# A change to a kernel

A Trainium2 kernel in raw Bass. Each change is traced through the code before it is run; then its result is given, and at the end why.

## The inputs

From the reference program:

~~~python
kernel_name = 'mk_flamingo_gated_d2_seqx_r4_f7f0a2'
~~~

The reference program's inputs, by name, type and shape:

~~~text
x: float32 [8, 256, 256]
ctx_1024: float32 [8, 120, 256]
mask_Bx1x1xS2_ff0: float32 [8, 1, 1, 120]
g_xattn: float32 [2]
g_ffn: float32 [2]
L0_xattn_Wq: float32 [256, 256]
L0_xattn_bq: float32 [256]
L0_xattn_Wk: float32 [256, 256]
L0_xattn_bk: float32 [256]
L0_xattn_Wv: float32 [256, 256]
L0_xattn_bv: float32 [256]
L0_xattn_Wo: float32 [256, 256]
L0_xattn_bo: float32 [256]
L0_ffn_router_w: float32 [256, 8]
L0_ffn_w_gate: float32 [8, 256, 688]
L0_ffn_w_up: float32 [8, 256, 688]
L0_ffn_w_down: float32 [8, 688, 256]
L1_xattn_Wq: float32 [256, 256]
L1_xattn_bq: float32 [256]
L1_xattn_Wk: float32 [256, 256]
L1_xattn_bk: float32 [256]
L1_xattn_Wv: float32 [256, 256]
L1_xattn_bv: float32 [256]
L1_xattn_Wo: float32 [256, 256]
L1_xattn_bo: float32 [256]
L1_ffn_router_w: float32 [8, 256]
L1_ffn_w1_all: float32 [8, 256, 256]
L1_ffn_w2_all: float32 [8, 256, 256]
~~~

## The kernel

This version passes the check below. Parts that the changes do not touch are left out, as marked.

~~~python
from contextlib import ExitStack
import concourse.bass as bass
from concourse import mybir
F32 = mybir.dt.float32
BF16 = mybir.dt.bfloat16
I32 = mybir.dt.int32
U32 = mybir.dt.uint32
ALU = mybir.AluOpType
ACT = mybir.ActivationFunctionType
X = mybir.AxisListType.X
P = 128
NEG = -1000000000.0
def need(eng, sem, value):
    if not isinstance(value, int) or value > 0:
        eng.wait_ge(sem, value)
def apart(eng, passed, *waits):
    for sem, v in waits:
        need(eng, sem, v)
    if any(not isinstance(v, int) for _, v in waits):
        eng.sem_inc(passed, 1)
def flamingo_kernel(nc, x, ctx_rows, mask, g_xattn, g_ffn, attn_w, attn_b, router_w, experts, out):
    NB, S, D = x.shape
    K = ctx_rows.shape[1]
    H = 16
    DH = D // H
    HP = P // DH
    KT = D // P
    NT = NB * S // P
    QT = S // P
# ... lines 30 to 32 left out
    TOPK = 2
    HID = [experts[0][0].shape[2], experts[1][0].shape[2]]
    KD = [-(-h // P) for h in HID]
    ROWS = NT * P * TOPK
    EARLY = 5
    N1 = -(-(EARLY * NT * P // NB * TOPK - NE * (P - 1)) // P)
    HALF = P // 2
    most = {x: min(NE, (ROWS // P - x) * P // (HALF + 1)) for x in range(ROWS // P - NE + 1, ROWS // P + 1)}
    FULL = min(f for f in range(ROWS // P) if all(2 * max(x - f, 0) + n <= NE for x, n in most.items()))
    BLOCKS = FULL + NE
# ... lines 43 to 46 left out
    DX = D + 2
    UPW = [2 * HID[0], HID[1]]
    EW = [KT * UPW[l] + KD[l] * D for l in range(2)]
    U3 = 3
    RING = 12
    NSEM = 6
    UX = (U3, RING)
    assert BLOCKS % RING == 0 and RING % NSEM == 0 and U3 < NSEM
    assert QT == 2 and KT == 2 and N1 < BLOCKS
    xs_dram = nc.dram_tensor("xs_dram", [NE * REGION + P, DX], F32, kind="Internal").ap()
    ys_dram = nc.dram_tensor("ys_dram", [ROWS + BLOCKS * P, D], F32, kind="Internal").ap()
    es = ExitStack()
    with es:
        def sb(name, shape, dt=F32):
            return es.enter_context(nc.sbuf_tensor(name, shape, dt))
        def sem(name):
            return es.enter_context(nc.semaphore(name))
        x_sb = sb("x_sb", [P, NT, D])
        w_all = sb("w_all", [P, NE * EW[0]])
        w_att = sb("w_att", [P, 4, KT, D])
# ... lines 67 to 71 left out
        bv = sb("bv", [P, D])
        bo = sb("bo", [P, D])
        bo_rows = sb("bo_rows", [P, D], BF16)
        gates = sb("gates", [P, 4])
        tg = sb("tg", [P, 4])
        mask3 = sb("mask3", [P, NB, K], BF16)
        mask_col = sb("mask_col", [P, NB])
        kv_at = (NE - 1) * EW[0]
        kT_all = w_all[:, kv_at:kv_at + NB * KT * K].rearrange("p (b m k) -> p b m k", b=NB, m=KT)
        v_early = sb("v_early", [P, 2, HP, 3, DH])
        v_late = w_all[:, kv_at + NB * KT * K:kv_at + NB * KT * K + (NB - 2) * HP * 3 * DH].rearrange(
# ... lines 83 to 85 left out
        ctx_sb = q_flat[:, 0:NB * D].rearrange("p (b d) -> p b d", b=NB)
        ctxT = w_all[:, (NE - 2) * EW[0]:(NE - 2) * EW[0] + KT * NB * K].rearrange("p (k b n) -> p k b n", k=KT, b=NB)
# ... lines 88 to 92 left out
        xn2 = sb("xn2", [P, 6, DX])
        share = sb("share", [P, 3968])
        probs = share[:, 0:2048].rearrange("p (h g j q) -> p h g j q", h=2, g=2, j=4)
        ctx_n = share[:, 3072:3328]
        mT = share[:, 3328:3392].bitcast(BF16)
        xn2T = share[:, 3456:3712].rearrange("p (k n) -> p k n", k=KT)
        xn1 = share[:, 2048:2560].rearrange("p (t d) -> p t d", t=QT)
        xn1T = share[:, 2560:3072].rearrange("p (k s) -> p k s", k=KT)
        act_sb = share[:, 0:688]
        h_sb = share[:, 688:1376]
# ... lines 103 to 108 stand in the diff
        ring_at = NE * EW[1] + NB * QT * TOPK * D
        y_ring = w_all[:, ring_at:ring_at + RING * D].rearrange("p (u d) -> p u d", u=RING)
        xg_ring = w_all[:, (NE - 3) * EW[0]:(NE - 3) * EW[0] + RING * DX].rearrange("p (u d) -> p u d", u=RING)
        assert ring_at + RING * D <= (NE - 3) * EW[0]
        xn2T_last = q_flat[:, 1280:1280 + KT * P].rearrange("p (k n) -> p k n", k=KT)
        zrow = q_flat[:, 2 * KT * 2 * S - DX:2 * KT * 2 * S]
        yg = w_all[:, NE * EW[1]:NE * EW[1] + NB * QT * TOPK * D].rearrange("p (b t k d) -> p b t k d", b=NB, t=QT, k=TOPK)
        mask_at = (NE - 3) * EW[0]
        mask_f = w_all[:, mask_at:mask_at + NB * K].rearrange("p (b k) -> p b k", b=NB)
        mask_hi = w_all[:, mask_at + NB * K:mask_at + NB * K + NB * K // 2].bitcast(BF16).rearrange("p (b k) -> p b k", b=NB)
        ctx_q = sb("ctx_q", [P, 2 * (2 * P + DH)])
        recT = sb("recT", [P, 2, 8])
        st1 = sb("st1", [P, 2, QT, 6])
        mv1 = sb("mv1", [P, 2, QT, 2])
        ve1 = sb("ve1", [P, 2, QT])
        rstd1 = sb("rstd1", [P, 2, QT])
        nm1 = sb("nm1", [P, 2, QT])
        st2 = sb("st2", [P, QT, 6])
        mv2 = sb("mv2", [P, QT, 2])
        ve2 = sb("ve2", [P, QT])
        rstd2 = sb("rstd2", [P, QT])
        nm2 = sb("nm2", [P, QT])
        full_e = share[:, 2048:2048 + NE * NT].rearrange("p (e t) -> p e t", e=NE)
        full_c = share[:, 2176:2176 + NE * NE].rearrange("p (e f) -> p e f", e=NE)
        full_j = share[:, 2240:2240 + N1 * NE].rearrange("p (j e) -> p j e", e=NE)
        full_n, full_at, full_u = (share[:, 2400 + n * NE:2400 + (n + 1) * NE] for n in range(3))
        full_x, full_t = (share[:, 2432 + n * N1:2432 + (n + 1) * N1] for n in range(2))
# ... lines 136 to 148 left out
        be = sb("be", [P, BLOCKS])
        tokid = sb("tokid", [P, NT])
        spare = sb("spare", [P, BLOCKS])
# ... lines 152 to 157 left out
        prod = sb("prod", [P, 2, TOPK, NE])
        idxf = sb("idxf", [P, 2, TOPK])
        top8 = sb("top8", [P, NT, 8])
        onehot = sb("onehot", [P, 2, TOPK, NE])
        maskb = sb("maskb", [P, 2, NE], BF16)
        cumb = sb("cumb", [P, NE], BF16)
        slotf = sb("slotf", [P, 2, TOPK])
        slot_now = sb("slot_now", [P, 2, 2, TOPK], I32)
        cnt = sb("cnt", [P, NE])
        pad_i = sb("pad_i", [P, NE], I32)
        xrow_i = sb("xrow_i", [P, BLOCKS], I32)
        woff_i = sb("woff_i", [P, BLOCKS], I32)
        srow_i = sb("srow_i", [P, NE], I32)
        zsum = sb("zsum", [P, NT])
        wcomb = sb("wcomb", [P, NT, TOPK])
# ... lines 173 to 178 left out
        sel_rows = sb("sel_rows", [P, 4, K], BF16)
# ... lines 180 to 191 left out
        mhalf = sb("mhalf", [P, QT])
        ps = es.enter_context(nc.psum_tensor("ps", [P, 8, 512], F32))
# ... lines 194 to 202 left out
        L_ctx = [sem(f"ctx_loaded{h}") for h in range(2)]
        L_exp = sem("experts_loaded")
        L_last = sem("last_expert_loaded")
        L_xg = [sem(f"block_loaded{u}") for u in range(NSEM)]
        D_y = [sem(f"block_stored{u}") for u in range(NSEM)]
# ... lines 208 to 213 stand in the diff
        C_sum = sem("part_rows_step")
        C_sel = sem("part_selectors_ready")
        C_mf = sem("mask_rows_zeroed")
        C_v = sem("consts_vector")
        C_a = sem("gates_ready")
# ... lines 219 to 223 left out
        p_k, p_xnT, p_q, p_v, p_ctx = (sem(n) for n in ("k_psum", "xn1T_psum", "q_psum", "v_psum", "ctxT_psum"))
# ... lines 225 to 230 left out
        a_k, a_xnT, a_q, a_ctx = (sem(n) for n in ("k_sb_ready", "xn1T_ready", "q_ready", "ctxT_ready"))
# ... lines 232 to 238 left out
        d_v = sem("values_ready")
# ... lines 240 to 257 left out
        b_x, b_up, b_h, b_hT, b_y = (sem(n) for n in ("blkT_psum", "up_psum", "h_used", "hT_psum", "y_psum"))
        e_x, e_act, e_hT, e_hTv, e_y, e_h = (sem(n) for n in ("blkT_ready", "act_ready", "hT_ready_a", "hT_ready_v", "y_ready", "h_ready"))
# ... lines 260 to 262 left out
        d_e0 = sem("first_experts_ready")
        d_xid = sem("block_tokens_read")
        g_dest = sem("block_rows_ready")
        block = es.enter_context(nc.Block())
        BANK_C = ((0, 1), (5, 7))
# ... lines 268 to 274 stand in the diff
            if G % NU == NU - 1:
                return ps[:, 5, KT * P:2 * KT * P] if G < NU else ps[:, 2, 0:KT * P]
            return ps[:, 6, 0:KT * P]
        LAST_LOGITS = ((7, 6, 3), (5, 5, 5))
        def rank_psum(B, n):
# ... lines 280 to 284 left out
        def run_blocks(l, step):
            for j in range(BLOCKS):
                step(j, j % U3, j == 0, j == BLOCKS - 1)
        J0 = (0, BLOCKS)
        def loads(l, j):
            n = [sum(1 if i < FULL else 2 for i in range(j % NSEM, z, NSEM)) for z in (BLOCKS, j + 1)]
            return n[0] * l + n[1]
        def stored(l, j):
            return D_y[j % NSEM], 16 * (BLOCKS // NSEM * l + j // NSEM + 1)
# ... lines 294 to 300 left out
        REST = HID[0] - (KD[0] - 1) * P
        LAST_K = HALF + REST
        DOWN = [[(c, c * P, P if c < KD[0] - 1 else LAST_K) for c in range(KD[0])],
                [(c, c * P, P) for c in range(KD[1])]]
        assert KD == [6, 2] and REST <= HALF and HID[1] == KD[1] * P
        WS0 = (4, BLOCKS)
        def by_weights(l, j):
            return WS0[l] <= j < FULL
# ... lines 309 to 314 stand in the diff
        stage_end = q_flat[:, 1008:1008 + KT * 3 * P].rearrange("p (k n) -> p k n", k=KT)
        assert 1008 + KT * 3 * P <= 2 * KT * 2 * S - DX
        def set_bank(j, n):
            return 3 * ((j - WS0[0]) % 2) + n
        def load_expert(eng, l, e, pace):
            loaded = L_last if l == 0 and e == NE - 1 else L_exp
            slot = w_all[:, bass.ds(e * EW[l], EW[l])]
            ups, down = experts[l][:-1], experts[l][-1]
# ... lines 323 to 327 left out
            dst = slot[:, KT * UPW[l]:EW[l]].rearrange("p (c n) -> p c n", c=KD[l])
            pace(2 if l == 0 else 1)
            if l == 0:
                eng.dma_start(dst[:, 0:KD[0] - 1, :], down[bass.ds(e, 1), 0:HID[0] - REST, :].rearrange(
                    "e (c p) n -> p (e c) n", p=P)).then_inc(loaded, 16)
                pace(3)
                eng.dma_start(dst[0:LAST_K, KD[0] - 1, :],
                              down[bass.ds(e, 1), HID[0] - LAST_K:HID[0], :].rearrange("e p n -> p (e n)")).then_inc(loaded, 16)
            else:
                eng.dma_start(dst, down[bass.ds(e, 1), :, :].rearrange("e (c p) n -> p (e c) n", p=P)).then_inc(loaded, 16)
# ... lines 338 to 343 left out
        def _(sp):
            xv = x.rearrange("b (t p) d -> p (b t) d", p=P)
            def load_att(l, i, s):
                sp.dma_start(w_att[:, i, :, :], attn_w[l][i].rearrange("(k p) n -> p k n", p=P)).then_inc(s, 16)
            def load_wo(l):
                for m in range(2):
                    sp.dma_start(w_att[64 * m:64 * m + 64, 3, :, :],
                                 attn_w[l][3][P * m:P * m + P, :].rearrange("(h r) n -> r h n", h=2)).then_inc(L_wo, 16)
            def load_ctx(h):
                sp.dma_start(ctx_sb[0:K, 4 * h:4 * h + 4, :],
# ... lines 354 to 360 left out
            sp.dma_start(bv[:, :], v_b.unsqueeze(0).to_broadcast([P, D])).then_inc(L_vr, 16)
# ... lines 362 to 364 left out
            sp.dma_start(bo[:, :], o_b.unsqueeze(0).to_broadcast([P, D])).then_inc(L_gates, 16)
# ... lines 366 to 372 left out
            for l in range(2):
                for e in range(NE - 1 if l == 0 else NE):
                    if l == 0 and e == NE - 2:
                        sp.wait_ge(p_k, 4)
                        sp.wait_ge(p_v, NB)
# ... lines 378 to 383 left out
                def load_block(j):
# ... lines 385 to 391 left out
                    n = P if j < FULL else HALF
                    sp.dma_start(block_x(l, j)[0:n, :], xs_dram[bass.ds(row, n), :]).then_inc(L_xg[j % NSEM], 16)
                    if j >= FULL:
                        row = sp.value_load(srow_i[0:1, j - FULL:j - FULL + 1], min_val=0, max_val=NE * REGION)
                        sp.dma_start(block_x(l, j)[HALF:P, :], xs_dram[bass.ds(row, HALF), :]).then_inc(L_xg[j % NSEM], 16)
# ... lines 397 to 422 left out
                if l == 0:
                    sp.dma_start(xs_dram[NE * REGION:NE * REGION + P, :], zrow).then_inc(D_pad, 16)
                    sp.dma_start(bv[:, :], v_b.unsqueeze(0).to_broadcast([P, D])).then_inc(L_b1, 16)
                    sp.dma_start(bo[:, :], o_b.unsqueeze(0).to_broadcast([P, D])).then_inc(L_b1, 16)
# ... lines 427 to 434 left out
                for j in range(FULL, BLOCKS):
# ... lines 436 to 439 left out
                        load_att(1, 1, L_wk)
                        load_att(1, 0, L_wq)
                        load_att(1, 2, L_wv)
                        load_wo(1)
# ... lines 444 to 450 stand in the diff
            ov = out.rearrange("b (t p) d -> p b t d", p=P)
            for b in range(NB):
                sp.wait_ge(d_comb, 2 * BY_V + 2 * (b + 1))
                sp.dma_start(ov[:, b, :, :], x_sb[:, 2 * b:2 * b + 2, :]).then_inc(D_out[b % 2], 16)
# ... lines 455 to 457 left out
        def _(g):
# ... lines 459 to 466 left out
            g.affine_select(out=hmask[:], in_=hmask[:], compare_op=ALU.is_ge, fill=0.0, base=0,
                            pattern=[[-DH, HP]], channel_multiplier=1).then_inc(C_g, 1)
# ... lines 469 to 471 left out
            g.affine_select(out=hmask[:], in_=hmask[:], compare_op=ALU.is_ge, fill=0.0, base=DH - 1,
                            pattern=[[DH, HP]], channel_multiplier=-1).then_inc(C_g, 1)
# ... lines 474 to 484 left out
            def late_consts():
# ... lines 486 to 495 left out
                ramp(thr_half[:], NT, HALF, HALF, 0).then_inc(C_g, 1)
                ramp(jrow[:], N1, 1, 0, 0).then_inc(C_g, 1)
                ramp(jrow_x[:], N1, P, -REGION, 0).then_inc(C_g, 1)
                ramp(tokid[:], NT, TOPK * P, 0, TOPK).then_inc(C_g, 1)
                ramp(spare[:], BLOCKS, P, ROWS, 1).then_inc(C_g, 1)
# ... lines 501 to 505 left out
            def part_consts():
# ... lines 507 to 514 left out
                g.tensor_copy(sel_rows[:, :, :], sel_sum[:, :].unsqueeze(2).to_broadcast([P, 4, K])).then_inc(C_sel, 1)
# ... lines 516 to 538 left out
            def token_numbers(B):
# ... lines 540 to 542 left out
                g.tensor_copy(xn2[:, s:s + 2, D], tokid[:, 2 * b:2 * b + 2]).then_inc(g_id, 1)
# ... lines 544 to 551 left out
            def store_block(l, j):
# ... lines 553 to 559 left out
                g.wait_ge(e_y, J + 1)
                g.indirect_dma_start(ys_dram, bass.IndirectOffsetOnAxis(ap=dest_i[:, w:w + 1], axis=0),
                                     block_y(l, j), None).then_inc(stored(l, j)[0], 16)
            for l in range(2):
# ... lines 564 to 600 left out
                def up_done(j, n):
                    g.wait_ge(b_up, 4 * j + n if l == 0 else 4 * BLOCKS + j + 1)
# ... lines 603 to 611 left out
                g.memset(zrow[:, D:D + 1], 1000000.0).then_inc(g_z, 1)
# ... lines 613 to 641 left out
        def _(a):
# ... lines 643 to 648 left out
            for g in range(4):
                a.dma_start(mask_f[Q4 * g:Q4 * g + 3, :, :], mask.unsqueeze(0).to_broadcast([3, NB, K])).then_inc(L_mask, 16)
            a.dma_start(mask_col[0:K, :], mask.rearrange("b k -> k b"), allow_slow_non_contiguous=True).then_inc(L_mcol, 16)
            a.wait_ge(C_id, 2)
            a.activation(first_act[:, :], ident[:, 0:1], ACT.Identity, scale=ident[:, 0:1])
            for l in range(2):
                def ctx_evac(h):
                    for k in range(KT):
                        a.wait_ge(p_ctx, 4 * l + 2 * h + k + 1)
                        a.copy(ctxT[:, k, 4 * h:4 * h + 4, :].rearrange("p b n -> p (b n)"),
                               ps[:, BANK_C[h][k], 0:4 * K]).then_inc(a_ctx, 1)
                def k_evac(h, m):
                    a.wait_ge(p_k, 4 * l + 2 * h + m + 1)
                    a.activation(kT_all[:, 4 * h:4 * h + 4, m, :], ps[:, BANK_K[l][h][m], 0:4 * K].rearrange("p (b n) -> p b n", b=4),
                                 ACT.Identity, bias=bk[:, l, m:m + 1]).then_inc(a_k, 1)
# ... lines 664 to 671 left out
                def xnT_evac(B, bank):
                    a.wait_ge(p_xnT, B + 1)
                    need(a, p_q, 2 * B)
                    a.copy(xn1T[:, :, :], ps[:, bank, :].rearrange("p (k n) -> p k n", k=KT)).then_inc(a_xnT, 1)
# ... lines 676 to 684 left out
                def max_evac(G):
                    a.wait_ge(p_m, G + 1)
                    need(a, p_e, G)
                    a.copy(mT, ps[:, 0, 0:P]).then_inc(a_m, 1)
                def exp(G, h):
# ... lines 690 to 694 left out
                    if l == 0:
                        a.activation(dst, src, ACT.Exp, bias=mask_col[0:K, b:b + 1]).then_inc(a_e[h], 1)
# ... lines 697 to 711 left out
                def weigh(b, k):
                    a.wait_ge(D_gl[b], 16)
# ... lines 714 to 778 left out
                def stage_weights(j, part, off):
                    src = w_all[:, bass.ds(off - EW[0], KT * UPW[0])].rearrange("p (k g n) -> p k g n", k=KT, g=2)
                    first = j == WS0[0]
                    if part == 0:
                        a.wait_ge(*((p_o, NU) if first else (b_up, 4 * (j - 1) + 1)))
                        a.copy(stage_gate[:, :, :], src[:, :, 0, 0:4 * P]).then_inc(a_stage, 1)
                    if part == 1:
                        a.wait_ge(*((p_o, NU) if first else (b_up, 4 * (j - 1) + 2)))
                        a.copy(stage_up[:, :, :], src[:, :, 1, 0:4 * P]).then_inc(a_stage, 1)
                    if part == 2:
                        a.wait_ge(*((p_lg, NU) if first else (b_up, 4 * (j - 1) + 4)))
                        for k in range(KT):
                            end = stage_end[:, k, :]
                            a.copy(end.rearrange("p (g n) -> p g n", g=3)[:, 0:3:2, :], src[:, k, :, 4 * P:5 * P])
                            i = a.copy(end[:, P:2 * P].rearrange("p (g n) -> p g n", g=2)[:, :, 0:REST], src[:, k, :, 5 * P:5 * P + REST])
# ... lines 794 to 798 left out
                def gates_by_weights(j):
                    more = j + 1 < FULL
                    if more:
                        off = stage_offset(j + 1)
# ... lines 803 to 805 left out
                    if more:
                        stage_weights(j + 1, 0, off)
                        stage_weights(j + 1, 1, off)
# ... lines 809 to 813 left out
                    a.activation(act_w[HALF:LAST_K, 5 * P:6 * P], ps[0:REST, set_bank(j, 2), P:2 * P],
                                 ACT.Silu).then_inc(e_act, 1)
                    if more:
                        stage_weights(j + 1, 2, off)
                def gates_by_tokens(j):
                    for q in range(2):
                        a.wait_ge(b_up, 4 * j + 2 * q + 1)
                        need(a, e_h, 2 * j - 1 + q)
                        a.activation(act_sb[:, 344 * q:344 * q + 344], ps[:, 2 * q, 0:344], ACT.Silu).then_inc(e_act, 1)
# ... lines 823 to 830 stand in the diff
                    else:
                        gates_by_tokens(j)
                    if j + 1 == WS0[0]:
                        off = stage_offset(j + 1)
                        for part in range(3):
                            stage_weights(j + 1, part, off)
                    if first:
# ... lines 838 to 840 left out
                    if last:
                        top_exp()
                def hT_evac(j):
                    a.wait_ge(b_hT, 2 * OLD0 + by_tokens(1, j) + 1)
                    need(a, b_y, BLOCKS + j - 1)
                    a.copy(hT[:, KD[1] * (j % 2):KD[1] * (j % 2) + KD[1], :],
                           ps[:, 4, 0:HID[1]].rearrange("p (c n) -> p c n", c=KD[1])).then_inc(e_hT, 1)
                def y_evac(j):
                    a.wait_ge(b_y, BLOCKS + j + 1)
                    if j >= RING:
                        a.wait_ge(*stored(1, j - RING))
                    a.copy(block_y(1, j), ps[:, 6, 0:D]).then_inc(e_y, 1)
                def blk1(j, u, first, last):
                    a.wait_ge(b_up, 4 * BLOCKS + j + 1)
                    a.wait_ge(e_h, 2 * BLOCKS + j - 1)
# ... lines 856 to 858 left out
                    if j >= 2:
                        y_evac(j - 2)
# ... lines 861 to 870 left out
                    if last:
                        hT_evac(j)
                        y_evac(j - 1)
                        y_evac(j)
                run_blocks(l, (blk0, blk1)[l])
        @block.vector
        def _(v):
# ... lines 878 to 891 left out
            def split_mask(piece):
                a, z = ((0, 2), (2, 4), (4, NB))[piece]
                part_f, part_hi, at_ = mask_f[:, a:z, :], mask_hi[:, a:z, :], 6 * piece
# ... lines 895 to 898 left out
                v.wait_ge(d_m, at_ + 1)
                for part in range(1, 3):
                    v.tensor_copy(part_hi, part_f).then_inc(d_m, 1)
                    v.wait_ge(d_m, at_ + 2 * part)
                    v.scalar_tensor_tensor(out=part_f, in0=part_hi, scalar=mk[:, 1:2] if part == 1 else sel[:, 2:3], in1=part_f,
                                           op0=ALU.mult, op1=ALU.add).then_inc(d_m, 1)
                    v.wait_ge(d_m, at_ + 2 * part + 1)
# ... lines 906 to 916 left out
            for l in range(2):
                def ln1_stats(B):
# ... lines 919 to 921 left out
                    need(v, a_xn1, B - 1)
                    for t in range(2):
                        v.bn_stats(st1[:, f, t, :], x_sb[:, 2 * b + t, :]).then_inc(d_st1, 1)
                    for t in range(2):
# ... lines 926 to 944 stand in the diff
                    need(v, d_part, 2 * G)
                    need(v, p_m, G)
                    v.tensor_reduce(m_part[:, 2 * h:2 * h + 2, 0:4],
                                    ps[:, 2 * h:2 * h + 2, 0:4 * K].rearrange("p g (j k) -> p g j k", j=4), X,
# ... lines 949 to 955 left out
                def divide(G):
# ... lines 957 to 960 left out
                    v.reciprocal(recT[:, :, :], ctx_q[:, DH:4 * P - DH].rearrange("p (e r) -> p e r", e=2)[:, :, 0:7 * Q4 + 1:Q4]
                                 ).then_inc(d_rec, 1)
                    v.wait_ge(d_rec, G + 1)
                    v.tensor_tensor(ctx_n.rearrange("p (n e d) -> p e n d", n=8, e=2),
                                    ctx_q[:, :].rearrange("p (e r) -> p e r", e=2)[:, :, 0:8 * Q4].rearrange(
                                        "p e (n c) -> p e n c", n=8)[:, :, :, 0:DH],
                                    recT[:, :, :].unsqueeze(3).to_broadcast([P, 2, 8, DH]), ALU.mult).then_inc(d_cn, 1)
                    v.wait_ge(d_cn, G + 1)
                    need(v, p_o, G - 1)
                    v.transpose(cT[:, G % 2, :, :].rearrange("p k q -> p (k q)"), ctx_n).then_inc(d_c, 1)
                def residual(G):
# ... lines 972 to 979 left out
                    need(v, a_xn2, G - 1)
                    v.bn_aggr(mv2[:, qt, :], st2[:, qt, :]).then_inc(d_mv2, 1)
                def logits_copy(G, bank):
                    v.wait_ge(p_lg, G + 1)
                    need(v, d_mask, G // 2)
                    v.tensor_copy(logits[:, G % 2, :], ps[:, bank, 2 * P:2 * P + NE]).then_inc(d_lg, 1)
                def route1(B):
# ... lines 987 to 995 left out
                    v.tensor_copy(idxf[:, :, :], idx8[:, :, 0:TOPK]).then_inc(d_r1, 1)
                    s = (NU * l + 2 * b) % 6
                    v.tensor_scalar(xn2[:, s:s + 2, D + 1], idx8[:, :, 0], 1.0, None, ALU.add).then_inc(d_e0, 1)
# ... lines 999 to 1001 left out
                    v.tensor_tensor(oh, iota8[:, :].unsqueeze(1).unsqueeze(1).to_broadcast([P, 2, TOPK, NE]),
                                    idxf[:, :, :].unsqueeze(3).to_broadcast([P, 2, TOPK, NE]), ALU.is_equal).then_inc(d_r1, 1)
# ... lines 1004 to 1014 left out
                def slots(B):
                    v.wait_ge(d_rk, B + 1)
                    v.tensor_tensor(prod[:, :, :, :], onehot[:, :, :, :],
                                    rk[:, :, :].unsqueeze(2).to_broadcast([P, 2, TOPK, NE]), ALU.mult).then_inc(d_r2, 1)
# ... lines 1019 to 1067 left out
                def x_evac(j):
# ... lines 1069 to 1073 left out
                    need(v, g_dest, J - RING + 1)
                    v.scalar_tensor_tensor(out=xid[:, w:w + 1], in0=rows[:, D + 1:D + 2], scalar=be[:, j:j + 1],
                                           in1=rows[:, D:D + 1], op0=ALU.not_equal, op1=ALU.add).then_inc(d_xid, 1)
                    need(v, b_up, 4 * j if l == 0 else 4 * BLOCKS + j)
                    v.tensor_copy(xgT[:, :, :], ps[:, 2 if j == 0 else 7, 0:KT * P].rearrange("p (k n) -> p k n", k=KT)).then_inc(e_x, 1)
                B0, G0 = NB * l, NU * l
                if l == 0:
# ... lines 1081 to 1085 left out
                    values(B0, 6)
                else:
                    query_bias(1)
                    v.wait_ge(L_b1, 32)
                    split_bias(1)
                    combine(0, 0)
# ... lines 1092 to 1103 stand in the diff
                if l == 0:
# ... lines 1105 to 1113 stand in the diff
                    if u + 1 < NU:
                        row_max(G + 1, 0)
                        row_max(G + 1, 1)
                        split_max(G + 1)
                    if u >= 1:
# ... lines 1119 to 1147 left out
                    if l == 0 and u in FILL_V:
                        values(B0 + FILL_V[u], 5)
# ... lines 1150 to 1152 left out
                def list_rest(part):
# ... lines 1154 to 1157 left out
                    if part == 0:
                        v.wait_ge(d_cnt, 2 * l + 2)
                        need(v, d_l2, F)
# ... lines 1161 to 1241 left out
                    if part == 10:
                        v.wait_ge(d_l2, F + 30)
                        v.tensor_reduce(be[:, FULL:BLOCKS], cmp_h, X, ALU.add).then_inc(d_l2, 1)
# ... lines 1245 to 1249 left out
                    if part == 11:
# ... lines 1251 to 1256 left out
                        v.tensor_scalar(be[HALF:P, FULL:BLOCKS], iota8[HALF:P, :], 1.0, None, ALU.add).then_inc(d_l2, 1)
# ... lines 1258 to 1278 left out
                def y_evac(j):
                    v.wait_ge(b_y, j + 1)
                    if j >= U3:
                        v.wait_ge(*stored(0, j - U3))
                    if j == 0:
                        v.wait_ge(d_c, NU)
                    v.tensor_copy(block_y(0, j), ps[:, 6, 0:D]).then_inc(e_y, 1)
# ... lines 1286 to 1335 left out
                def by_weights0(j):
# ... lines 1337 to 1339 left out
                    v.wait_ge(b_y, j)
                    v.tensor_tensor(hT[:, 0:4, :], act_w[:, 0:4 * P].rearrange("p (c n) -> p c n", c=4),
# ... lines 1342 to 1344 left out
                    v.tensor_tensor(hT[:, 4, :], act_w[:, 4 * P:5 * P], ps[:, set_bank(j, 2), 2 * P:3 * P], ALU.mult)
                    v.tensor_tensor(hT[HALF:LAST_K, 5, :], act_w[HALF:LAST_K, 5 * P:6 * P], ps[HALF:LAST_K, set_bank(j, 2), P:2 * P],
                                    ALU.mult).then_inc(e_h, 1)
                    y_evac(j - 1)
                    beside0(j)
                def blk0(j, u, first, last):
# ... lines 1351 to 1353 left out
                    if first:
# ... lines 1355 to 1358 left out
                    for q in range(2):
                        v.wait_ge(e_act, 2 * j + q + 1)
                        v.wait_ge(b_up, 4 * j + 2 * q + 2)
                        need(v, b_hT, 2 * by_tokens(0, j))
                        v.tensor_tensor(h_sb[:, 344 * q:344 * q + 344], act_sb[:, 344 * q:344 * q + 344],
                                        ps[:, 2 * q + 1, 0:344], ALU.mult).then_inc(e_h, 1)
                    if first:
# ... lines 1366 to 1380 stand in the diff
                    if not last:
                        if j + 1 == N1:
                            v.wait_ge(d_l2, LIST2 + 17)
                        if j + 1 == FULL:
                            v.wait_ge(d_l2, 2 * LIST2)
                        x_evac(j + 1)
                    v.wait_ge(e_act, 2 * BLOCKS + j + 1)
# ... lines 1388 to 1396 left out
        def _(t):
            t.wait_ge(C_id, 2)
            for l in range(2):
                def ctx_t(h):
                    t.wait_ge(L_ctx[h], 16 * l + 16)
                    for k in range(KT):
                        for b in range(4 * h, 4 * h + 4):
                            i = t.transpose(ps[:, BANK_C[h][k], (b % 4) * K:(b % 4 + 1) * K], ctx_sb[0:K, b, k * P:(k + 1) * P],
                                            ident[0:K, 0:K])
                        i.then_inc(p_ctx, 1)
                def k_proj(h, m):
                    t.wait_ge(a_ctx, 4 * l + 2 * h + 2)
                    for k in range(KT):
                        i = t.matmul(ps[:, BANK_K[l][h][m], 0:4 * K], w_att[:, 1, k, m * P:(m + 1) * P],
# ... lines 1411 to 1422 stand in the diff
                        for q in range(QT):
                            i = t.transpose(ps[:, bank, k * S + q * P:k * S + (q + 1) * P], xn1[:, q, k * P:(k + 1) * P], ident[:, :])
                    i.then_inc(p_xnT, 1)
                def q_proj(B, m, bank):
                    t.wait_ge(a_xnT, B + 1)
                    for k in range(KT):
                        i = t.matmul(ps[:, bank, 0:S], w_att[:, 0, k, m * P:(m + 1) * P], xn1T[:, k, :],
                                     start=(k == 0), stop=(k == KT - 1))
                    i.then_inc(p_q, 1)
                def scores(G):
                    b, qt, f = G % NU // 2, G % 2, G // 2 % 2
                    t.wait_ge(a_q, G // 2 + 1)
                    t.wait_ge(a_k, 4 * l + 2 * (b // 4) + 2)
                    if l == 0:
                        for g in range(4):
                            rows = slice(Q4 * g, Q4 * g + Q4)
                            t.matmul(ps[:, g, 0:4 * K].rearrange("p (j k) -> p j k", j=4), ones[rows, :],
                                     mask3[rows, b:b + 1, :].to_broadcast([Q4, 4, K]), start=True, stop=False)
                    for j in range(4):
                        for g in range(4):
                            rows = slice(Q4 * g, Q4 * g + Q4)
                            i = t.matmul(ps[:, g, j * K:(j + 1) * K], qT[rows, f, j // 2, j % 2, qt * P:(qt + 1) * P],
                                         kT_all[rows, b, j // 2, :], start=(l == 1), stop=(l == 1 or j == 3))
                    i.then_inc(p_s, 1)
                def shifted(G):
                    b, qt, f = G % NU // 2, G % 2, G // 2 % 2
                    t.wait_ge(a_m, G + 1)
                    for m in range(KT):
                        for g in range(4):
                            rows = slice(Q4 * g, Q4 * g + Q4)
                            t.matmul(ps[0:K, 4 + g, 2 * m * P:2 * (m + 1) * P].rearrange("p (e q) -> p e q", e=2),
                                     kT_all[rows, b, m, :], qT[rows, f, m, :, qt * P:(qt + 1) * P], start=True, stop=False)
                        for j in (2 * m, 2 * m + 1):
                            for g in range(4):
                                rows = slice(Q4 * g, Q4 * g + Q4)
                                i = t.matmul(ps[0:K, 4 + g, j * P:(j + 1) * P], sel_rows[rows, j, :], mT[rows, :],
# ... lines 1459 to 1465 left out
                def values(G, h):
                    b = G % NU // 2
                    t.wait_ge(a_e[h], G + 1)
                    if h == 0:
                        t.wait_ge(d_v, G // 2 + 1)
                    for e in range(2):
                        for qd in range(4):
                            m, g = qd // 2, qd % 2
                            n = HP * m + 4 * h + 2 * g + e
                            i = t.matmul(ps[Q4 * qd:Q4 * qd + Q4, 4, (2 * e + h) * P:(2 * e + h + 1) * P],
                                         value_rows(b)[:, n // 2, e:e + 2, :].rearrange("p s d -> p (s d)"),
                                         probs[0:K, h, g, 2 * m + e, :], start=True, stop=True)
                    i.then_inc(p_pv[h], 1)
# ... lines 1479 to 1489 left out
                def route(G, bank):
                    t.wait_ge(a_x2, G + 1)
                    xT = xn2T_last if G % NU >= NU - 2 else xn2T
                    for k in range(KT):
                        i = t.matmul(ps[:, bank, 2 * P:2 * P + NE], xT[:, k, :], wr[:, l, k, :], start=(k == 0), stop=(k == KT - 1))
                    i.then_inc(p_lg, 1)
                def ranks(B):
                    t.wait_ge(d_mask, B + 1)
                    need(t, d_cum, 2 * B)
# ... lines 1499 to 1508 left out
                def block_t(j):
                    t.wait_ge(L_xg[j % NSEM], 16 * loads(l, j))
                    need(t, e_x, J0[l] + j)
# ... lines 1512 to 1514 left out
                def idle_products(n, bank):
                    for _ in range(n):
                        t.matmul(ps[:, bank, 0:4 * K], ident_b[:, :], sel_rows[:, :, :].rearrange("p j k -> p (j k)"),
                                 start=True, stop=True)
                B0, G0 = NB * l, NU * l
                if l == 0:
# ... lines 1521 to 1528 left out
                    k_proj(0, 0)
                    x_t(B0, 2)
                    k_proj(0, 1)
# ... lines 1532 to 1535 left out
                    v_proj(B0, 6)
                    t.wait_ge(C_g, 13)
                    t.wait_ge(d_m, 6)
                    scores(G0)
                    t.wait_ge(a_k, 2)
                    v_proj(B0 + 1, 4)
                    t.wait_ge(d_v, 1)
                    x_t(B0 + 1, 6)
# ... lines 1544 to 1578 stand in the diff
                t.wait_ge(*((L_vr, 32) if l == 0 else (L_small1, 48)))
                for u in range(NU):
                    b, even, nxt = at(u)
                    B, G = B0 + b, G0 + u
                    if u + 1 < NU:
# ... lines 1584 to 1602 left out
                    if l == 0 and u == 0:
                        t.wait_ge(a_ctx, 4)
                        t.wait_ge(d_v, 2)
                    if l == 1 and u == 0:
                        t.wait_ge(d_v, 2 * NB)
                    if l == 0 and u - 1 in FILL_V:
                        t.wait_ge(d_v, FILL_V[u - 1] + 1)
                    if l == 0 and u - 1 in (2, 3):
                        t.wait_ge(a_k, u)
# ... lines 1612 to 1631 left out
                    values(G, 0)
# ... lines 1633 to 1660 left out
                def up(j, off):
                    t.wait_ge(e_x, J0[l] + j + 1)
                    for n, (bank, col, w) in enumerate(UP[l]):
                        if l == 0:
                            need(t, e_h, 2 * j - 1 + n // 2) if n % 2 else need(t, e_act, 2 * j - 1 + n // 2)
                        else:
                            t.wait_ge(e_act, 2 * BLOCKS + j - 1)
                            bank = j % 2
# ... lines 1669 to 1672 left out
                        for k in range(KT):
                            r = P if j < FULL else HALF
                            i = t.matmul(ps[0:r, bank, 0:w], xgT[:, k, 0:r], w_all[:, bass.ds(off + (k * UPW[l] + col - EW[l]), w)],
                                         start=(k == 0), stop=(k == KT - 1))
                            if j >= FULL:
                                at_ = (j - FULL) * EW[l] + k * UPW[l] + col
                                i = t.matmul(ps[HALF:P, bank, 0:w], xgT[:, k, HALF:P], w_all[:, at_:at_ + w],
                                             start=(k == 0), stop=(k == KT - 1))
                        i.then_inc(b_up, 1)
                def up_by_weights(j):
# ... lines 1683 to 1685 left out
                    def chunk(n, at_, stage, c):
                        for k in range(KT):
                            i = t.matmul(ps[:, set_bank(j, n), at_ * P:(at_ + 1) * P], stage[:, k, c * P:(c + 1) * P], xgT[:, k, :],
# ... lines 1689 to 1702 left out
                def h_t0(j):
                    t.wait_ge(e_h, 2 * j + 2)
                    if j == 0:
                        t.wait_ge(d_ct, NU)
                    need(t, e_hT, by_tokens(0, j))
                    for c, at_, _ in DOWN[0]:
                        if c == 4:
                            i.then_inc(b_hT, 1)
                            need(t, e_hTv, by_tokens(0, j))
                            if j == 0:
                                t.wait_ge(d_o, G1 + 1)
                            if j == 1:
                                t.wait_ge(a_x2, G1 + 1)
                        n = min(P, HID[0] - at_)
                        i = t.transpose(ps[0:n, 4 + c // 4, (c % 4) * P:(c % 4 + 1) * P], h_sb[:, at_:at_ + n], ident[:, :])
                    i.then_inc(b_hT, 1)
                def h_t1(j):
                    t.wait_ge(e_h, 2 * BLOCKS + j + 1)
                    t.wait_ge(e_hT, OLD0 + by_tokens(1, j))
# ... lines 1722 to 1728 stand in the diff
                        t.wait_ge(e_hT, OLD0 * l + by_tokens(l, j) + 1)
                    if l == 0 and not by_weights(0, j):
                        t.wait_ge(e_hTv, by_tokens(0, j) + 1)
                    need(t, e_y, J0[l] + j)
                    if j == 0:
# ... lines 1734 to 1740 stand in the diff
                        if j >= FULL:
                            at_ = (j - FULL) * EW[l] + KT * UPW[l] + c * D
                            i = t.matmul(ps[HALF:P, 6, 0:D], h[:, HALF:P], w_all[0:r, at_:at_ + D],
                                         start=(c == 0), stop=(c == KD[l] - 1))
                    i.then_inc(b_y, 1)
# ... lines 1746 to 1751 left out
                offs = {}
                def blk0(j, u, first, last):
                    offs[j] = weights(j) if j else first_off
                    if not first and not by_weights(0, j - 1):
                        h_t0(j - 1)
# ... lines 1757 to 1767 left out
                    else:
                        up(j, offs[j])
                    if j == 0:
                        x2_t(G1 - 1)
                        out_proj(G1)
                        t.wait_ge(d_lg, G1 - 1)
                    if j == 1:
                        t.wait_ge(e_hTv, 1)
# ... lines 1776 to 1785 stand in the diff
                    up(j, offs[j])
                    if j == 0:
                        x2_t(G1 - 1)
                    if not last:
                        block_t(j + 1)
# ... lines 1791 to 1794 left out
                    if j >= 2:
                        down(j - 2, offs[j - 2])
# ... lines 1797 to 1807 left out
                    if last:
                        h_t1(j)
                        down(j - 1, offs[j - 1])
                        down(j, offs[j])
                run_blocks(l, (blk0, blk1)[l])
def kernel(**inputs):
# ... lines 1814 to 1818 left out
    def dram(name, a):
        a = np.ascontiguousarray(a)
        arrays[name] = a
        return nc.dram_tensor(name, a.shape, mybir.dt.from_np(a.dtype), kind="ExternalInput").ap()
    I = {k: np.asarray(v) for k, v in inputs.items()}
    attn_w, attn_b, router_w, experts = [], [], [], []
    for l in range(2):
        ws = [I[f"L{l}_xattn_W{c}"] for c in "qkvo"]
        attn_w.append([dram(f"w{c}{l}", w.T if l else w) for c, w in zip("qkvo", ws)])
        bs = [I[f"L{l}_xattn_b{c}"] for c in "qkvo"]
# ... lines 1829 to 1840 left out
~~~

## The check

Each version is built for the chip and then run in the instruction-level simulator with its race detector on. The run must end, and the outputs must be finite and agree with the reference within bounds. A version can fail by a data race, a semaphore race, a deadlock, NaN or inf, wrong values, a read of memory that it has not written, or a refusal by the build. The simulator fills memory that was never written with NaN and refuses most reads of bytes that still belong to an earlier tile. The race detector takes semaphore waits and drains, with what follows from them, as order. Queue order serves between TensorE's matmuls and transposes, except in the row-tile case below; on another engine it does not order a compute instruction's write after an earlier compute instruction's read, whatever the distance. It also counts as data races, when nothing orders them, two engines on one PSUM bank and 32-partition quadrant, reads included; two matmuls from different row tiles of one tiling mode into one bank and quadrant; and two Pool instructions in which different Q7 cores both read or both write the same 16 partitions, the cores being counted from each operand's start partition. A wait on an engine's compute instruction covers its earlier compute instructions. Most reads of SBUF or PSUM bytes last written under another tensor's name are refused, padding included.

## Change 1, to the kernel above

~~~diff
--- before.py
+++ after.py
@@ -103,6 +103,7 @@
         act_pair = share[:, 0:2 * HID[1]].rearrange("p (f n) -> p f n", f=2)
         h_pair = share[:, 688:688 + 2 * HID[1]].rearrange("p (f n) -> p f n", f=2)
         hT = share[:, 1376:2144].rearrange("p (c n) -> p c n", c=6)
+        hT_last = share[:, 2144:2912].rearrange("p (c n) -> p c n", c=6)
         xgT = share[:, 2144:2400].rearrange("p (k n) -> p k n", k=KT)
         xg = share[:, 2400:2400 + U3 * DX].rearrange("p (u d) -> p u d", u=U3)
         y_sb = share[:, 3174:3174 + U3 * D].rearrange("p (u d) -> p u d", u=U3)
@@ -208,6 +209,7 @@
         D_sc = [[sem(f"tile{t}_scattered{b}") for t in range(2)] for b in range(NB)]
         D_pad = sem("pads_scattered")
         D_gl = [sem(f"results_loaded{b}") for b in range(NB)]
+        D_first = [D_gl[0], sem("results_loaded0_tile1")]
         D_out = [sem(f"out_stored{i}") for i in range(2)]
         C_id = sem("identity_ready")
         C_g = sem("consts_pool")
@@ -268,7 +270,7 @@
         BANK_K = (((4, 5), (7, 7)), ((4, 2), (0, 1)))
         def value_rows(b):
             return v_early[0:K, b, :, :, :] if b < 2 else v_late[0:K, b - 2, :, :, :]
-        BANK_V = (6, 7, 5)
+        PAIR_V = (6, 7, 5, 4)
         def out_psum(G):
             return ps[:, (5, 2)[G // NU], 0:D] if G % NU == NU - 1 else ps[:, 1, 0:D]
         def x2_psum(G):
@@ -309,6 +311,9 @@
         def by_tokens(l, j):
             return len([i for i in range(j) if not by_weights(l, i)])
         OLD0 = by_tokens(0, BLOCKS)
+        assert (BLOCKS - 1) % U3 == U3 - 1 and 2144 + 6 * P <= 2400 + (U3 - 1) * DX
+        def h_cols(l, j):
+            return hT_last if l == 0 and j == BLOCKS - 1 else hT
         act_w = share[:, 0:KD[0] * P]
         stage_gate = w_att[:, 0:2, :, :].rearrange("p a k n -> p (a k n)").rearrange("p (k n) -> p k n", k=KT)
         stage_up = w_att[:, 2:4, :, :].rearrange("p a k n -> p (a k n)").rearrange("p (k n) -> p k n", k=KT)
@@ -444,7 +449,11 @@
                     load_block(j)
                 for j in range(BLOCKS - NSEM, BLOCKS):
                     sp.wait_ge(*stored(l, j))
-                for b in range(NB):
+                for t in range(QT):
+                    sp.dma_start(yg[:, 0, t, :, :].rearrange("p k d -> p (k d)"),
+                                 ys_dram[t * P * TOPK:(t + 1) * P * TOPK, :].rearrange(
+                                     "(p k) d -> p (k d)", k=TOPK)).then_inc(D_first[t], 16)
+                for b in range(1, NB):
                     sp.dma_start(yg[:, b, :, :, :].rearrange("p t k d -> p t (k d)"),
                                  ys_dram[b * QT * P * TOPK:(b + 1) * QT * P * TOPK, :].rearrange(
                                      "(t p k) d -> p t (k d)", t=QT, k=TOPK)).then_inc(D_gl[b], 16)
@@ -823,8 +832,9 @@
                     if j < 2:
                         x2_evac(G1 - 1 + j)
                     a.wait_ge(b_hT, 2 * by_tokens(0, j) + 1)
-                    need(a, b_y, j)
-                    a.copy(hT[:, 0:4, :], ps[:, 4, 0:4 * P].rearrange("p (c n) -> p c n", c=4)).then_inc(e_hT, 1)
+                    if j < BLOCKS - 1:
+                        need(a, b_y, j)
+                    a.copy(h_cols(0, j)[:, 0:4, :], ps[:, 4, 0:4 * P].rearrange("p (c n) -> p c n", c=4)).then_inc(e_hT, 1)
                 def blk0(j, u, first, last):
                     if by_weights(0, j):
                         gates_by_weights(j)
@@ -926,19 +936,22 @@
                         v.wait_ge(d_st1, 2 * B + t + 1)
                         v.bn_aggr(mv1[:, f, t, :], st1[:, f, t, :]).then_inc(d_mv1, 1)
                 def combine(L, b):
-                    v.wait_ge(D_gl[b], 16 * (L + 1))
+                    if b:
+                        v.wait_ge(D_gl[b], 16 * (L + 1))
                     for k in range(TOPK):
                         for t in range(2):
+                            if b == 0 and k == 0:
+                                v.wait_ge(D_first[t], 16 * (L + 1))
                             if k:
                                 v.wait_ge(d_c1, 2 * (BY_V * L + b) + t + 1)
                             xt = x_sb[:, 2 * b + t, :]
                             v.scalar_tensor_tensor(out=xt, in0=yg[:, b, t, k, :], scalar=wcomb[:, 2 * b + t, k:k + 1],
                                                    in1=xt, op0=ALU.mult, op1=ALU.add).then_inc(d_comb if k else d_c1, 1)
-                def values(B, bank):
+                def values(B, bank, at_=0):
                     b = B % NB
                     v.wait_ge(p_v, B + 1)
                     v.wait_ge(*((L_vr, 16) if l == 0 else (L_b1, 32)))
-                    v.tensor_tensor(value_rows(b)[:, :, 0:3:2, :], ps[0:K, bank, 0:D].rearrange("p (g s d) -> p g s d", s=2, d=DH),
+                    v.tensor_tensor(value_rows(b)[:, :, 0:3:2, :], ps[0:K, bank, at_ * D:(at_ + 1) * D].rearrange("p (g s d) -> p g s d", s=2, d=DH),
                                     bv[0:K, :].rearrange("p (g s d) -> p g s d", s=2, d=DH), ALU.add).then_inc(d_v, 1)
                 def row_max(G, h):
                     v.wait_ge(p_s, G + 1)
@@ -1092,12 +1105,12 @@
                     v.wait_ge(d_comb, 2)
                     ln1_stats(B0)
                     for b in range(4):
-                        values(B0 + b, BANK_V[b % 3])
+                        values(B0 + b, PAIR_V[b // 2], b % 2)
                     combine(0, 1)
                     v.wait_ge(d_comb, 4)
                     ln1_stats(B0 + 1)
-                    for b in range(4, 6):
-                        values(B0 + b, BANK_V[b % 3])
+                    for b in range(4, NB):
+                        values(B0 + b, PAIR_V[b // 2], b % 2)
                 row_max(G0, 0)
                 row_max(G0, 1)
                 split_max(G0)
@@ -1105,9 +1118,6 @@
                     v.wait_ge(L_mcol, 16)
                     v.tensor_scalar(mask_col[0:K, :], mask_col[0:K, :], NEG, None, ALU.mult).then_inc(C_v, 2)
                     values(B0 + 1, 4)
-                else:
-                    values(B0 + 6, 4)
-                    values(B0 + 7, 5)
                 for u in range(NU):
                     b, even, nxt = at(u)
                     B, G = B0 + b, G0 + u
@@ -1366,15 +1376,17 @@
                         residual(G1)
                     if not last:
                         next_x(j)
-                    if not first:
+                    if not first and not last:
                         y_evac(j - 1)
                     v.wait_ge(b_hT, 2 * by_tokens(0, j) + 2)
-                    need(v, b_y, j)
-                    v.tensor_copy(hT[:, 4, :], ps[:, 5, 0:P])
-                    if first:
-                        v.memset(hT[0:HALF, 5, :], 0.0)
-                    v.tensor_copy(hT[HALF:LAST_K, 5, :], ps[0:REST, 5, P:2 * P]).then_inc(e_hTv, 1)
+                    if not last:
+                        need(v, b_y, j)
+                    v.tensor_copy(h_cols(0, j)[:, 4, :], ps[:, 5, 0:P])
+                    if first or last:
+                        v.memset(h_cols(0, j)[0:HALF, 5, :], 0.0)
+                    v.tensor_copy(h_cols(0, j)[HALF:LAST_K, 5, :], ps[0:REST, 5, P:2 * P]).then_inc(e_hTv, 1)
                     if last:
+                        y_evac(j - 1)
                         y_evac(j)
                     beside0(j)
                 def blk1(j, u, first, last):
@@ -1411,12 +1423,14 @@
                                      ctxT[:, k, 4 * h:4 * h + 4, :].rearrange("p b n -> p (b n)"),
                                      start=(k == 0), stop=(k == KT - 1))
                     i.then_inc(p_k, 1)
-                def v_proj(B, bank):
-                    b = B % NB
-                    t.wait_ge(a_ctx, 4 * l + 2 * (b // 4) + 2)
-                    for k in range(KT):
-                        i = t.matmul(ps[0:K, bank, 0:D], ctxT[:, k, b, :], w_att[:, 2, k, :], start=(k == 0), stop=(k == KT - 1))
-                    i.then_inc(p_v, 1)
+                def v_proj(B, bank, n=1):
+                    t.wait_ge(a_ctx, 4 * l + 2 * ((B + n - 1) % NB // 4) + 2)
+                    for at_ in range(n):
+                        b = (B + at_) % NB
+                        for k in range(KT):
+                            i = t.matmul(ps[0:K, bank, at_ * D:(at_ + 1) * D], ctxT[:, k, b, :], w_att[:, 2, k, :],
+                                         start=(k == 0), stop=(k == KT - 1))
+                    i.then_inc(p_v, n)
                 def x_t(B, bank):
                     t.wait_ge(a_xn1, B + 1)
                     for k in range(KT):
@@ -1544,35 +1558,27 @@
                     ctx_t(1)
                 else:
                     t.wait_ge(e_x, BLOCKS)
-                    t.wait_ge(e_y, BLOCKS)
                     ctx_t(0)
                     ctx_t(1)
                     t.wait_ge(L_wk, 32)
-                    k_proj(0, 0)
-                    k_proj(0, 1)
-                    t.wait_ge(a_ctx, 4 * l + 4)
-                    k_proj(1, 0)
-                    k_proj(1, 1)
+                    for h in range(2):
+                        for m in range(KT):
+                            k_proj(h, m)
                     t.wait_ge(L_wv, 32)
+                    t.wait_ge(e_y, BLOCKS)
                     t.wait_ge(C_vz, 1)
-                    for b in range(3):
-                        v_proj(B0 + b, BANK_V[b])
-                    t.wait_ge(d_v, B0 + 1)
-                    v_proj(B0 + 3, BANK_V[0])
+                    for n in range(NB // 2):
+                        if n == 3:
+                            t.wait_ge(a_k, 4 * l + 1)
+                        v_proj(B0 + 2 * n, PAIR_V[n], 2)
                     t.wait_ge(L_wq, 32)
                     t.wait_ge(a_k, 4 * l + 4)
                     x_t(B0, 2)
-                    t.wait_ge(d_v, B0 + 2)
-                    v_proj(B0 + 4, BANK_V[1])
-                    t.wait_ge(d_v, B0 + 3)
-                    v_proj(B0 + 5, BANK_V[2])
                     for m in range(KT):
                         q_proj(B0, m, (3, 1)[m])
                     scores(G0)
-                    t.wait_ge(d_v, B0 + 6)
+                    t.wait_ge(d_v, B0 + 2)
                     x_t(B0 + 1, 6)
-                    v_proj(B0 + 6, 4)
-                    v_proj(B0 + 7, 5)
                 if l == 0:
                     t.wait_ge(C_sel, 2)
                 max_t(G0)
@@ -1722,7 +1728,7 @@
                     for c in range(KD[1]):
                         i = t.transpose(ps[:, 4, c * P:(c + 1) * P], h_pair[:, j % 2, c * P:(c + 1) * P], ident[:, :])
                     i.then_inc(b_hT, 1)
-                def down(j, off):
+                def down(j, off, between=None):
                     if by_weights(l, j):
                         t.wait_ge(e_h, 2 * j + 2 if l == 0 else 2 * BLOCKS + j + 1)
                     else:
@@ -1734,7 +1740,9 @@
                         t.wait_ge(*((d_lg, G1) if l == 0 else (a_x2, G1)))
                     for c, _, r in DOWN[l]:
                         n = P if j < FULL else HALF
-                        h = hT[0:r, c + KD[1] * (j % 2) * l, :]
+                        if c == KD[0] // 2 and between is not None:
+                            between()
+                        h = h_cols(l, j)[0:r, c + KD[1] * (j % 2) * l, :]
                         i = t.matmul(ps[0:n, 6, 0:D], h[:, 0:n],
                                      w_all[0:r, bass.ds(off + (KT * UPW[l] + c * D - EW[l]), D)],
                                      start=(c == 0), stop=(c == KD[l] - 1))
@@ -1776,10 +1784,10 @@
                         x2_t(G1)
                     if not last:
                         block_t(j + 1)
-                    if not first:
+                    if not first and not last:
                         down(j - 1, offs[j - 1])
                     if last:
-                        h_t0(j)
+                        down(j - 1, offs[j - 1], lambda: h_t0(j))
                         down(j, offs[j])
                 def blk1(j, u, first, last):
                     offs[j] = weights(j) if j else first_off
~~~

### Trace

**Step 1. The hunks, in order.**
- `hT_last`: a new view of `share[:, 2144:2912]`, beside `xgT` (2144:2400) and the `xg` ring (from 2400).
- `D_first`: `D_gl[0]` plus one new semaphore.
- `PAIR_V = (6, 7, 5, 4)` replaces `BANK_V`.
- An assert, and `h_cols`, which picks `hT_last` for the last layer-0 block.
- SP: the load of `yg[:, 0]` becomes two DMAs, one per tile.
- ACT: the hT copy goes through `h_cols`; its `b_y` wait is dropped on the last block.
- `combine`: waits per tile for b = 0. `values` gains `at_`.
- Vector, layer 1: all eight `values` now come before `row_max(G0, 0)`; the later two are removed.
- Vector `blk0`: on the last block `y_evac(j - 1)` moves after the hT copies, and a memset is added.
- PE: `v_proj` takes n; the layer-1 prologue is reordered and `e_y` is waited on later; `down` takes `between`; the last `h_t0` runs inside `down(j - 1)`.

**Step 2. Does hT_last fit over bytes that are dead?** DX = 258, so the slots of `xg` are 2400..2658, 2658..2916 and 2916..3174. `hT_last` ends at 2912. The assert puts the last block in slot 2, from 2916. Overlapped are `xgT`, slot 0 (block BLOCKS-3) and slot 1 (block BLOCKS-2).
- `xgT`: read last by `up(last)` on PE. ACT and Vector write `hT_last` only after `b_hT` of the last block, from a later PE instruction.
- DMA writes to slots 0 and 1: PE's `block_t` waits `L_xg`, and `b_hT` follows.
- Vector's own earlier read `rows[:, D + 1:D + 2]`, `rows[:, D:D + 1]`: in slot 0 that is 2656 and 2657, and column 4 of `hT_last` starts at 2144 + 512 = 2656. Queue order is not enough for this write after a read. However, that read precedes the copy that increments `e_x`; PE's `up` waits `e_x`, and Vector later waits `b_up`, so there is a semaphore path. In slot 1 those columns are 2914 and 2915, outside the view.

**Step 3. Is every byte that down(last) reads from hT_last written?** HID[0] = 688, so REST = 48 and LAST_K = 112. ACT writes columns 0 to 3 and Vector column 4. Column 5 gets rows 0:64 from `if first or last: v.memset(...)` and rows 64:112 from the copy that carries `e_hTv`. The matmul reads rows 0:112. The memset precedes the increment, so the wait covers it. No NaN can come from here.

**Step 4. Who overwrites hT_last next, and is down(last) done?** `xn1` (2048:2560) is written by ACT in layer 1. It needs `ln1_stats(B0)`, which follows `combine(0, 0)`, which waits `D_first`. SP issues those loads after `sp.wait_ge(*stored(l, j))` for the last six blocks; Pool's store waits `e_y`, and `y_evac` waits `b_y`. The path closes. `xn1T` comes later still.

**Step 5. Last block: deadlock?** PE runs `down(BLOCKS-2)`, needing `e_hT`, `e_hTv` and `e_y` = BLOCKS-2, the last given by `y_evac(BLOCKS-3)` in Vector's previous block. It issues c = 0, 1, 2, then at c = 3 `h_t0(last)`. That waits `e_h` = 2·last + 2: Vector's products need `b_up` from `up(last)`, already issued, and `b_hT` of the previous block, issued at the start of this one. Nothing there needs `b_y` of BLOCKS-2. That is why `y_evac(j - 1)` had to move: left before the `b_hT` wait it would not deadlock, but it would delay. PE then does c = 3 to 5 and raises `b_y`. Vector copies, raises `e_hTv`, then runs `y_evac(j - 1)`; `down(last)` waits `e_y`, which follows. `y_evac(last)` ends it. No cycle.

**Step 6. Interleaving and PSUM.** The group in bank 6 stays open while transposes write banks 4 and 5. The Trainium skill's PSUM page has `first_mm` clear bits only in the bank written, so bank 6 keeps its sums. Banks 4 and 5 were freed by the `e_hT` and `e_hTv` waits in `h_t0`. Meanwhile `hT` is read for c = 3 to 5 and only `hT_last` is written, so the dropped `b_y` waits are not needed. For layer 1, DOWN has c = 0, 1, so `between` is never reached.

**Step 7. e_y moved past ctx_t and k_proj.** The banks touched early are 0, 1, 5, 7, then 4, 2, 0, 1.
- 0 to 3 held the last `up` results; `h_t0(last)` waited `e_h`, which follows Vector's reads and, through `e_act`, ACT's.
- 4 and 5: `down(last)` waited `e_hT` and `e_hTv`.
- 7: `e_x` = BLOCKS is still waited first.
- 6, read by `y_evac(last)`, is first written by `v_proj`, after `t.wait_ge(e_y, BLOCKS)`.

`ctxT` and `kT_all` overwrite layer-0 weights, but ACT writes them after `p_ctx` and `p_k`, which come after all `down` matmuls on PE.

**Step 8. Removed a_ctx wait.** `k_proj(1, 0)` writes bank 0, read by `ctx_evac(0)`. `k_proj` itself waits `4 * l + 2 * h + 2` = 8, the value removed. Closed.

**Step 9. v_proj pairs.** Each writes 2·256 fp32, exactly one bank. The second `start` clears bits, not data, and the first group is finished.
- n = 0: bank 6, after `e_y`.
- n = 1, 2: banks 7 and 5, read by `ctx_evac(1)`; a_ctx = 8 was waited.
- n = 3: bank 4, read by `k_evac(0, 0)`; `a_k` = 5 is waited, which covers that evacuation if it is ACT's first; ACT's call lines are left out.

`p_v` goes 10, 12, 14, 16. `values` waits 9 to 16, so Vector never reads a bank half written. One engine alone increments it.

**Step 10. Reuse of these banks.** `x_t(B0 + 1, 6)` waits `d_v` = 10, both readers of bank 6. `shifted(G0)` writes banks 4 to 7; `t.wait_ge(d_v, 2 * NB)` remains at u = 0, and `max_t` depends on Vector work after all `values`. `x_t(B0, 2)` still waits `a_k` = 8. PE waits on no `values` before issuing all four pairs, so Vector's longer prologue cannot block it.

**Step 11. D_first.** The DMAs together cover the same rows and bytes as before. `combine(L, 0)` waits tile t's semaphore at k = 0 before any read, and k = 1 comes after both. Could `weigh(b, k)` with b = 0 miss tile 1? `combine(0, 0)` on Vector owns b = 0; the calls of `weigh` are left out.

**Step 12. Weighing.** No fault was found. The riskiest new access is the write of `hT_last` over `xgT` and `xg`, closed by the `b_hT` wait after `up(last)` and the assert on slot 2. Some risk remains in unseen uses of `D_gl[0]` and `share`. The forecast is a pass.

Verdict before the run: it passes the check (chance of passing: 85 in 100).

### Result

The version passed the check. It also gave the right result on a Trainium2 chip.

## Why change 1 passed

A near version failed with a semaphore race:

~~~text
SemaphoreRace: DVE (I-7629) waits for semaphore $148 results_loaded0 >= 16, which can be met by SP (I-941) (incremented it to 16) and also by SP (I-942) (incremented it to 32): on hardware the wait may pass after either.
~~~

From that version to this one:

~~~diff
--- before.py
+++ after.py
@@ -210,4 +210,5 @@
         D_pad = sem("pads_scattered")
         D_gl = [sem(f"results_loaded{b}") for b in range(NB)]
+        D_first = [D_gl[0], sem("results_loaded0_tile1")]
         D_out = [sem(f"out_stored{i}") for i in range(2)]
         C_id = sem("identity_ready")
@@ -452,5 +453,5 @@
                     sp.dma_start(yg[:, 0, t, :, :].rearrange("p k d -> p (k d)"),
                                  ys_dram[t * P * TOPK:(t + 1) * P * TOPK, :].rearrange(
-                                     "(p k) d -> p (k d)", k=TOPK)).then_inc(D_gl[0], 16)
+                                     "(p k) d -> p (k d)", k=TOPK)).then_inc(D_first[t], 16)
                 for b in range(1, NB):
                     sp.dma_start(yg[:, b, :, :, :].rearrange("p t k d -> p t (k d)"),
@@ -941,5 +942,5 @@
                         for t in range(2):
                             if b == 0 and k == 0:
-                                v.wait_ge(D_gl[0], 32 * L + 16 * (t + 1))
+                                v.wait_ge(D_first[t], 16 * (L + 1))
                             if k:
                                 v.wait_ge(d_c1, 2 * (BY_V * L + b) + t + 1)
~~~

The easiest place to break was the split load of `yg[:, 0]`. SP issues two DMAs back to back, and `combine` now reads tile 0 as soon as tile 0 has landed. What keeps this right is `.then_inc(D_first[t], 16)` with `v.wait_ge(D_first[t], 16 * (L + 1))`: each semaphore gets one DMA per layer, so in layer 0 only that DMA can bring it to 16. Layer 1's loads come only after the layer-1 block stores, which depend on layer 0's `combine(0, 0)`.

The near version sent both DMAs to `D_gl[0]` and waited `32 * L + 16 * (t + 1)`. Its message names the wait at 16, which SP (I-941) and SP (I-942) can both meet. They are likely the t = 0 and t = 1 loads, and DVE (I-7629) the first wait of `combine(0, 0)`.

The deciding rule stands in the Trainium skill's DMA page as well as in the message. A DMA's +16 arrives as up to 16 separate increments, issue order does not fix completion order, and two DMAs in flight on one semaphore can fill a count before the earlier one has landed. `combine` could then read stale `yg`, so the near fault is a real chip hazard; the near version on a chip is not run.

The trace in hindsight. The forecast was right. Step 11 touched the deciding place: it noted that `combine(L, 0)` waits tile t's own semaphore before any read. It did not ask what one shared semaphore would do, so the real risk was closed without its reason. Steps 2, 5 and 9 closed the other large risks: the `hT_last` overlay, the interleaved last block and the paired banks.



Step 9 (order of `k_evac(0, 0)`) and Step 11 (calls of `weigh`) rested on left-out lines. The result settles, for the simulator's detector, the doubt about unseen uses of `D_gl[0]` and `share`. The chip run showed right values, which alone does not prove the absence of a race.

To carry over. When one DMA load is split into two that are in flight together and a consumer waits for the first part alone, check that each part has its own semaphore; a lower count on a shared one does not say which part has landed.
